# A change to a kernel

A Trainium2 kernel in raw Bass. Each change is traced through the code before it is run; then its result is given, and at the end why.

## The inputs

From the reference program:

~~~python
kernel_name = 'mk_perceiver_d2_seqx_r8_4eccc6'
~~~

The reference program's inputs, by name, type and shape:

~~~text
x: float32 [8, 32, 256]
ctx_2048: float32 [8, 512, 256]
mask_BxS2_bk0: bool [8, 512]
L0_attn_norm_w: float32 [256]
L0_attn_norm_b: float32 [256]
L0_attn_x_proj_w: float32 [256, 256]
L0_attn_dt_proj_w: float32 [256, 128]
L0_attn_dt_proj_b: float32 [256]
L0_attn_A_log: float32 [256, 64]
L0_attn_D_param: float32 [256]
L0_attn_out_proj_w: float32 [256, 256]
L0_ffn_gate_w: float32 [256, 64]
L0_ffn_bias: float32 [64]
L0_ffn_w_gate: float32 [64, 256, 96]
L0_ffn_w_up: float32 [64, 256, 96]
L0_ffn_w_down: float32 [64, 96, 256]
L0_ffn_ws_gate: float32 [256, 96]
L0_ffn_ws_up: float32 [256, 96]
L0_ffn_ws_down: float32 [96, 256]
L1_xattn_Wq: float32 [256, 256]
L1_xattn_bq: float32 [256]
L1_xattn_Wkv: float32 [256, 512]
L1_xattn_bkv: float32 [512]
L1_xattn_Wp: float32 [256, 256]
L1_xattn_bp: float32 [256]
L1_attn_W_in: float32 [1024, 256]
L1_attn_conv_w: float32 [512, 1, 4]
L1_attn_conv_b: float32 [512]
L1_attn_W_out: float32 [256, 512]
L1_attn_W_mlp1: float32 [1024, 256]
L1_attn_W_mlp2: float32 [256, 1024]
L1_ffn_gate_weight: float32 [16, 256]
L1_ffn_w_gate: float32 [16, 256, 176]
L1_ffn_w_up: float32 [16, 256, 176]
L1_ffn_w_down: float32 [16, 176, 256]
L1_ffn_ws_gate: float32 [256, 352]
L1_ffn_ws_up: float32 [256, 352]
L1_ffn_ws_down: float32 [352, 256]
~~~

## The kernel

This version passes the check below. Parts that the changes do not touch are left out, as marked.

~~~python
import concourse.bass as bass
from concourse import mybir
from contextlib import ExitStack
F32 = mybir.dt.float32
BF16 = mybir.dt.bfloat16
F16 = mybir.dt.float16
I16 = mybir.dt.int16
I32 = mybir.dt.int32
ALU = mybir.AluOpType
ACT = mybir.ActivationFunctionType
AX = mybir.AxisListType
ds = bass.ds
P = 128
B, L, D = 8, 32, 256
T = B * L
TC = T // P
KC = D // P
S = 512
# ... lines 19 to 25 left out
K_PARTS = 3
KPS = 2
# ... lines 28 to 30 left out
E0, K0, F0 = 64, 6, 96
G0, KG0 = 8, 4
CAP0 = 2 * (T * K0 // E0)
# ... lines 34 to 48 left out
        self.eng, self.sem, self.n = eng, sem, 0
# ... lines 50 to 100 left out
        nc.tensor.matmul(bank[:, 0:width * P].rearrange("p (a b) -> p a b", a=width), g["identb"][:, :], moving,
                         start=True, stop=True)
# ... lines 103 to 107 left out
        last = nc.tensor.matmul(out[:, j, :], g["onesb"][0:K_PARTS * 32, :], g["bias_rows"][:, cols], start=False, stop=True)
# ... lines 109 to 126 left out
    def sb(name, shape, dt=F32):
        return ctx.enter_context(nc.sbuf_tensor(name, shape, dt))
    def banks(name):
        return ctx.enter_context(nc.psum_tensor(name, [P, 8, 512], F32))
    def sem(name):
        return ctx.enter_context(nc.semaphore(name))
# ... lines 133 to 135 left out
    g["ident"] = sb("ident", [P, P])
    g["identb"] = sb("ident_bf16", [P, P], BF16)
    g["ones"] = sb("ones", [P, P])
    g["onesb"] = sb("ones_bf16", [P, P], BF16)
    g["before"] = sb("before_bf16", [P, P], BF16)
# ... lines 141 to 157 left out
def xattn0_stage(nc, d, g):
    ctx, sb, banks, sem = scope(nc)
    x, ident, identb = g["x"], g["ident"], g["identb"]
    with ctx:
# ... lines 162 to 175 left out
        ps = banks("a_psum")
# ... lines 177 to 202 left out
        with nc.Block() as block:
# ... lines 204 to 234 left out
            def _(dve):
                step = Steps(dve, chain)
                dve.wait_ge(bkv_in, 16)
                for q in range(K_PARTS):
                    src = ([bkv] + bias_rest)[q]
# ... lines 240 to 336 left out
def scan_stage(nc, d, g):
    ctx, sb, banks, sem = scope(nc)
    x, ident = g["x"], g["ident"]
    DCH = D // P
    NT = 4
# ... lines 342 to 346 left out
    with ctx:
# ... lines 348 to 369 left out
        ps = banks("b_psum")
# ... lines 371 to 405 left out
        out_psum = sem("b_out_psum")
# ... lines 407 to 419 left out
        with nc.Block() as block:
            @block.sync
            def _(sp):
# ... lines 423 to 429 left out
                src = d["c_scratch"].rearrange("(g n) t -> g (n t)", n=NT)
                for q in range(4):
                    part = slice(q * TILES // 4, (q + 1) * TILES // 4)
                    sp.dma_start(cb[:, part, :], src[part, :].partition_broadcast(P)).then_inc(cb_in, 16)
# ... lines 434 to 454 left out
            def _(dve):
# ... lines 456 to 473 left out
                nc.vector.tensor_scalar(sp_u, sp_e, 1.0, None, ALU.add).then_inc(spu_ready, 1)
# ... lines 475 to 485 left out
                nc.vector.tensor_tensor(dtT[:, :, :], sp_d, sp_relu, ALU.add).then_inc(dt_ready, 1)
# ... lines 487 to 492 left out
                def scan(m):
# ... lines 494 to 497 left out
                    nc.vector.tensor_tensor_scan(h[s][:, :], dA[s % 2][:, :], ps[:, 2 * (s % 2):2 * (s % 2) + 2, :]
                                                 .rearrange("p a b -> p (a b)"), 0.0, ALU.mult, ALU.add).then_inc(h_ready, 1)
                def pair(m, s):
                    dve.wait_ge(hc_ready, m + 1)
                    hv = h[s][:, :].rearrange("p (t n q) -> p t n q", t=TC, n=NT)
                    nc.vector.tensor_tensor(hv[:, :, 0:NT // 2], hv[:, :, 0:NT // 2], hv[:, :, NT // 2:NT],
                                            ALU.add).then_inc(pair_ready, 1)
# ... lines 505 to 512 left out
                dve.wait_ge(out_psum, 1)
                step(nc.vector.tensor_tensor(x[:, :, :], x[:, :, :], ps[:, 6:8, 0:D], ALU.add))
            @block.scalar
            def _(act):
# ... lines 517 to 541 left out
                def decay(c, n, m, s):
                    act.wait_ge(h_ready, m + (UN - 1))
                    out = dA[s % 2][:, :].rearrange("p (t n b l) -> p t n b l", t=TC, n=NT, l=L)
                    src = dtT[:, c, :].rearrange("p (t b l) -> p t b l", t=TC, l=L)[:, :, :, 1:L]
# ... lines 546 to 550 left out
                    if m == TILES + UN:
                        act.wait_ge(y_psum, 1)
                        nc.scalar.activation(yT[:, 0, :], ps[:, 4, 0:T], ACT.Copy).then_inc(yT_ready, 1)
                tiles_of(decay)
            @block.tensor
            def _(pe):
# ... lines 557 to 559 left out
                transpose_tokens(nc, ps[:, 1, :], z, ident).then_inc(zT_psum, 1)
# ... lines 561 to 587 left out
                for c in range(DCH):
                    last = nc.tensor.matmul(ps[:, 4 + c, 0:T], ident[:, :], zDT[:, c, :], start=True, stop=False,
                                            skip_group_check=True)
# ... lines 591 to 608 left out
                def sum_states(c, n, m, s):
# ... lines 610 to 616 left out
                    for j in range(NT // 2):
                        last = nc.tensor.matmul(ps[:, 4 + c, 0:T], ident[:, :], hv[:, j], start=False, stop=False,
                                                skip_group_check=True)
                    last.then_inc(y_added, 1)
                    if n == TILES - 1:
                        nc.tensor.matmul(ps[:, 4 + c, 0:T], g["zeros"][:, :], zDT[:, c, :], start=False, stop=True,
                                         skip_group_check=True).then_inc(y_psum, 1)
# ... lines 624 to 626 left out
                project(1).then_inc(out_psum, 1)
# ... lines 628 to 633 left out
def route1(nc, dve, step, r, sem_exp):
# ... lines 635 to 643 left out
    nc.vector.tensor_tensor(r.w[:, :, :], r.sel[:, :, :], r.ext[:, :, 0:E1], ALU.mult).then_inc(r.w_ready, 1)
class Space:
    pass
GRP = 4
NGRP = E0 // GRP
PAIRS = GRP // 2
SLOTS = GRP * CAP0
HALF = P // 2
# ... lines 652 to 655 left out
SPLIT_AT = 4
FAR = 4096.0
def load_experts0(sp, g, d, grp, s):
    sp.dma_start(g["w0"][s][:, 0:WGU0], d["w0gu"][grp]).then_inc(g["w0_in"][s], 16)
    sp.dma_start(g["w0"][s][0:F0, WGU0:SLOT0], d["w0dn"][grp]).then_inc(g["w0_in"][s], 16)
def route0(nc, step, r, sem_sel):
    step(nc.vector.tensor_tensor(r.ext[:, :, 0:E0], r.scores[:, :, :],
                                 r.bias[:, :].unsqueeze(1).to_broadcast([P, TC, E0]), ALU.add))
    per = E0 // G0
# ... lines 665 to 668 left out
    step(nc.vector.tensor_tensor(r.gext[:, :, 0:G0], r.m8[:, :, :, 0], r.m8[:, :, :, 1], ALU.add))
# ... lines 670 to 673 left out
    step(nc.vector.tensor_scalar(r.gneg[:, :, :], r.gmask[:, :, :], NEG, -NEG, ALU.mult, ALU.add))
    e4 = r.ext[:, :, 0:E0].rearrange("p t (q e) -> p t q e", q=G0)
    step(nc.vector.tensor_tensor(e4, e4, r.gmask[:, :, :].unsqueeze(3).to_broadcast([P, TC, G0, per]), ALU.mult))
    step(nc.vector.tensor_tensor(e4, e4, r.gneg[:, :, :].unsqueeze(3).to_broadcast([P, TC, G0, per]), ALU.add))
# ... lines 678 to 680 left out
    nc.vector.tensor_tensor(r.selb[:, :, :], r.rep[:, :, 0:E0], r.ext[:, :, 0:E0], ALU.not_equal).then_inc(sem_sel, 1)
    step(nc.vector.tensor_tensor(r.sel[:, :, :], r.rep[:, :, 0:E0], r.ext[:, :, 0:E0], ALU.not_equal))
    step(nc.vector.tensor_scalar(r.pos[:, :, :], r.sel[:, :, :], -FAR, FAR, ALU.mult, ALU.add))
def weigh0(nc, step, r, sem_w):
    step(nc.vector.tensor_tensor(r.w[:, :, :], r.sel[:, :, :], r.scores[:, :, :], ALU.mult))
    step(nc.vector.tensor_reduce(r.sum[:, :], r.w[:, :, :], AX.X, ALU.add))
    step(nc.vector.reciprocal(r.sum[:, :], r.sum[:, :]))
# ... lines 688 to 693 stand in the diff
    def sem(name):
        g["spent_late"].append(new_sem(name))
        return g["spent_late"][-1]
    x, ident = g["x"], g["ident"]
    XT, GU, AT, ST, OUT, ACC = range(6)
    with ctx:
        gate_w = sb("c_gate_w", [P, KC, E0])
        xn = sb("c_xn", [P, TC, D])
        xnT = sb("c_xnT", [P, KC, T])
        xp = [sb(f"c_xn_part{q}", [P, TC, D], BF16) for q in range(3)]
# ... lines 704 to 717 stand in the diff
        r = Space()
        r.scores = sb("c_scores", [P, TC, E0])
        r.ext = sb("c_ext", [P, TC, E0 + 8 - K0])
        r.rep = sb("c_rep", [P, TC, E0 + 8 - K0])
        r.sel = sb("c_sel", [P, TC, E0])
        r.selb = sb("c_selb", [P, TC, E0], BF16)
        r.w = sb("c_w", [P, TC, E0])
        r.pos = sb("c_pos", [P, TC, E0])
        r.top = sb("c_top", [P, TC, 8])
        r.sum = sb("c_sum", [P, TC])
        r.bias = sb("c_bias", [P, E0])
# ... lines 729 to 737 left out
        scale = sb("c_scale", [P, KPS * H])
        rscale = sb("c_rscale", [P, KPS * H])
        rest = g["early_rest"]
        ps = banks("c_psum")
        acc = [ps[:, ACC, t * D:(t + 1) * D] for t in range(TC)]
# ... lines 743 to 749 stand in the diff
        early_banks = [ps[:, 6 + s, :] for s in range(2)]
        kq_ready = sem("c_kq_ready")
        part0_ready = sem("c_part0_ready")
        krest_ready = sem("c_krest_ready")
        part1_ready = sem("c_part1_ready")
# ... lines 755 to 757 left out
        pads_ready = sem("c_pads_ready")
# ... lines 759 to 762 left out
        part_ready = sem("c_part_ready")
        rest_ready = sem("c_rest_ready")
# ... lines 765 to 768 left out
        shared_a_ready = sem("c_shared_a_ready")
        shared_aT_done = sem("c_shared_aT_done")
        shared_aT_ready = sem("c_shared_aT_ready")
        sel_ready = sem("c_sel_ready")
        w_ready = sem("c_w_ready")
# ... lines 774 to 780 stand in the diff
        silu_ready = sem("c_silu_ready")
        a_ready = sem("c_a_ready")
        aT_done = sem("c_aT_done")
        aT_ready = sem("c_aT_ready")
# ... lines 785 to 791 stand in the diff
            @block.sync
            def _(sp):
                sp.dma_start(gate_w[:, :, :], d["gatec"]).then_inc(small_in, 16)
                sp.dma_start(r.bias[:, :], d["bias0"]).then_inc(small_in, 16)
                load_context(sp, d, g, EARLY_PROJECTED - 1)
# ... lines 797 to 802 left out
                for grp in range(4, NGRP):
                    sp.wait_ge(down_done, grp - 3)
                    load_experts0(sp, g, d, grp, grp % 4)
            @block.gpsimd
            def _(pool):
                nc.gpsimd.memset(r.ext[:, :, E0:], NEG).then_inc(pads_ready, 1)
                nc.gpsimd.memset(r.gext[:, :, G0:], NEG).then_inc(pads_ready, 1)
# ... lines 810 to 817 stand in the diff
                pool.wait_ge(part_ready, 2)
                pool.wait_ge(rest_ready, 1)
                nc.gpsimd.tensor_tensor(xp[2][:, :, :], xr[:, :, :], xp[1][:, :, :], ALU.subtract).then_inc(part_ready, 1)
                for spent in g["spent"]:
# ... lines 822 to 836 stand in the diff
                        nc.gpsimd.tensor_tensor(rest[m % 2][:, :, :], g["early_k"][m][:, :, :], g["early_parts"][m][:, 0],
                                                ALU.subtract).then_inc(krest_ready, 1)
                    if at == 1 and 0 <= m < EARLY_PROJECTED:
                        pool.wait_ge(part1_ready, m + 1)
                        pool.wait_ge(krest_ready, m + 1)
                        nc.gpsimd.tensor_tensor(g["early_parts"][m][:, 2], rest[m % 2][:, :, :], g["early_parts"][m][:, 1],
                                                ALU.subtract).then_inc(g["early_split"], 1)
                pool.wait_ge(g["early_split"], EARLY_PROJECTED)
            @block.vector
            def _(dve):
                step = Steps(dve, chain)
                ln.vector(dve, step, xn, x, xn_ready)
                dve.wait_ge(pads_ready, 2)
                dve.wait_ge(small_in, 32)
                dve.wait_ge(scores_ready, 1)
                route0(nc, step, r, sel_ready)
                dve.wait_ge(count_done, 1)
                nc.vector.tensor_tensor(r.pos[:, :, :], r.pos[:, :, :], count_psum, ALU.add).then_inc(pos_ready, 1)
                dve.wait_ge(pos_ready, 1)
# ... lines 856 to 884 stand in the diff
                    axes = [P, KPS * H, HD]
                    if at == 0:
                        dve.wait_ge(g["early_read"], len(FIRST_HALVES) + len(SECOND_HALVES))
                        step(nc.vector.tensor_reduce(am[:, :], k3, AX.X, ALU.max, apply_absolute_value=True))
                        step(nc.vector.tensor_scalar(scale[:, :], am[:, :], 1.0 / 127.0, 1e-8, ALU.mult, ALU.max))
                        step(nc.vector.reciprocal(rscale[:, :], scale[:, :]))
                    else:
                        step(nc.vector.tensor_tensor(i3, k3, rscale[:, :].unsqueeze(2).to_broadcast(axes), ALU.mult))
                        nc.vector.tensor_tensor(k3, i3, scale[:, :].unsqueeze(2).to_broadcast(axes), ALU.mult).then_inc(kq_ready, 1)
                        dve.wait_ge(kq_ready, m + 1)
                def values_max(q):
                    cols = slice(q * D // 4, (q + 1) * D // 4)
# ... lines 897 to 902 stand in the diff
                                        ps[:, GU, 0:TC * GU0].rearrange("p (t f) -> p t f", t=TC)[:, :, F0:], ALU.mult)\
# ... lines 904 to 918 stand in the diff
                    elif 0 <= it - QUANTIZE_AT - 2 * EARLY_PROJECTED < 4:
                        values_max(it - QUANTIZE_AT - 2 * EARLY_PROJECTED)
                dve.wait_ge(added, NGRP)
                step(nc.vector.tensor_tensor(x[:, :, :], x[:, :, :], ps[:, ACC, :].rearrange("p (t c) -> p t c", t=TC), ALU.add))
            @block.scalar
            def _(act):
# ... lines 925 to 929 left out
                nc.scalar.activation(xnT[:, :, :], ps[:, OUT, :].rearrange("p (k t) -> p k t", k=KC),
                                     ACT.Copy).then_inc(xnT_ready, 1)
# ... lines 932 to 934 left out
                nc.scalar.activation(xp[0][:, :, :], xn[:, :, :], ACT.Copy).then_inc(part_ready, 1)
                act.preload_act_table(ACT.Silu)
                act.wait_ge(rest_ready, 1)
                nc.scalar.activation(xp[1][:, :, :], xr[:, :, :], ACT.Copy).then_inc(part_ready, 1)
                keep_half(nc, act, g, 7, early_banks[1])
                keep_half(nc, act, g, 8, early_banks[0])
                act.wait_ge(shared_done, 1)
# ... lines 942 to 948 stand in the diff
                        act.wait_ge(gu_done, grp - 1)
                    nc.scalar.activation(xT[grp % 2][:, :, 0:SLOTS], xt_psum, ACT.Copy).then_inc(xT_ready, 1)
# ... lines 951 to 963 stand in the diff
                def split1(m):
                    act.wait_ge(krest_ready, m + 1)
                    nc.scalar.activation(g["early_parts"][m][:, 1], rest[m % 2][:, :, :], ACT.Copy).then_inc(part1_ready, 1)
                for it in range(NGRP + 4):
                    if it < NGRP:
                        keep_gathered(it)
                    if it == 0:
# ... lines 971 to 980 stand in the diff
                    if at == 1 and 0 <= m < EARLY_PROJECTED:
                        split1(m)
            @block.tensor
            def _(pe):
# ... lines 985 to 995 left out
                transpose_tokens(nc, ps[:, OUT, :], xn, ident).then_inc(xnT_done, 1)
# ... lines 997 to 1009 left out
                for t in range(TC):
                    for u, part in ((0, gate_s), (1, up_s)):
                        at = t * GU0 + u * F0
# ... lines 1013 to 1016 left out
                nc.tensor.matmul(ps[:, ACC, :].rearrange("p (a b) -> p a b", a=4), g["zeros"][:, :],
                                 g["zeros"][:, :].unsqueeze(1).to_broadcast([P, 4, P]), start=True, stop=False,
                                 skip_group_check=True)
# ... lines 1020 to 1023 left out
                    last = nc.tensor.matmul(count_psum[:, t, :], g["before"][:, :], r.selb[:, t, :], start=(t == 0), stop=True)
                last.then_inc(count_done, 1)
                pe.wait_ge(part_ready, 3)
                pe.wait_ge(pos_ready, 1)
                def turn_shared():
                    pe.wait_ge(shared_a_ready, 1)
                    for t in range(TC):
                        last = nc.tensor.transpose(at_psum[:, t, :], shared_a[:, t, :], ident[:, :])
                    last.then_inc(shared_aT_done, 1)
                def down_shared():
                    pe.wait_ge(shared_aT_ready, 1)
                    for t in range(TC):
                        nc.tensor.matmul(acc[t], shared_aT[:, t, :], down_s, start=False, stop=False, skip_group_check=True)
                def gather(grp):
                    pe.wait_ge(pick_ready, grp + 1)
                    if grp >= 1:
                        pe.wait_ge(xT_ready, grp)
# ... lines 1041 to 1055 stand in the diff
                            for h in range(2):
                                e = 2 * q + h
                                last = nc.tensor.matmul(gu_psum[h * HALF:(h + 1) * HALF, q, :],
                                                        xT[grp % 2][:, k, e * CAP0:e * CAP0 + HALF], w[:, k, e, :],
# ... lines 1060 to 1066 stand in the diff
                        pe.wait_ge(shared_aT_ready, 1)
                    for q in range(PAIRS):
# ... lines 1069 to 1087 stand in the diff
                            last = nc.tensor.matmul(out_psum[h * HALF:(h + 1) * HALF, q, :],
                                                    aT[grp % 2][:, q, h * HALF:(h + 1) * HALF], w[:, 2 * q + h, :],
                                                    start=True, stop=True, skip_group_check=True)
# ... lines 1091 to 1102 stand in the diff
                        gather(it)
# ... lines 1104 to 1116 stand in the diff
                        add_back(it - 4)
def moe1_stage(nc, d, g):
    ctx, sb, banks, sem = scope(nc)
    x, ident, identb = g["x"], g["ident"], g["identb"]
    PARTS = K_PARTS * 32
    LAG = 2
    with ctx:
# ... lines 1124 to 1126 left out
        silu = [sb(f"f_silu{s}", [P, T]) for s in range(2)]
        prod = [sb(f"f_prod{s}", [P, T]) for s in range(2)]
        a = [sb(f"f_a{s}", [P, T]) for s in range(3)]
        wparts = sb("f_w_parts", [P, TC, PARTS], BF16)
        wrest = [sb(f"f_w_rest{q}", [P, TC, E1]) for q in range(K_PARTS - 1)]
# ... lines 1132 to 1143 left out
        ps = banks("f_psum")
# ... lines 1145 to 1148 left out
        acc = [ps[:, 6 + t, 0:D] for t in range(TC)]
# ... lines 1150 to 1153 left out
        pads_ready = sem("f_pads_ready")
# ... lines 1155 to 1158 left out
        r.w_ready = sem("f_w_ready")
        score_ready = sem("f_score_ready")
        max_ready = sem("f_max_ready")
        wpart_ready = sem("f_wpart_ready")
        wrest_ready = sem("f_wrest_ready")
# ... lines 1164 to 1169 left out
        a_ready = sem("f_a_ready")
        down_done = sem("f_down_done")
        acc_done = sem("f_acc_done")
        with nc.Block() as block:
# ... lines 1174 to 1177 left out
            def _(pool):
                nc.gpsimd.memset(r.ext[:, :, E1:], NEG).then_inc(pads_ready, 1)
                nc.gpsimd.memset(wparts[:, :, :], 0.0).then_inc(pads_ready, 1)
            @block.vector
            def _(dve):
# ... lines 1183 to 1185 left out
                def multiply(c):
                    dve.wait_ge(silu_ready, c + 1)
                    if c < SHARED1:
                        nc.vector.tensor_tensor(a[c % 3][:, :], silu[c % 2][:, :], up_psum[c % 2], ALU.mult).then_inc(a_ready, 1)
# ... lines 1190 to 1192 left out
                def weigh(c):
                    dve.wait_ge(prod_ready, c - SHARED1 + 1)
                    dve.wait_ge(spread_ready, c - SHARED1 + 1)
                    dve.wait_ge(down_done, c - 2)
                    nc.vector.tensor_tensor(a[c % 3][:, :], prod[c % 2][:, :], w_psum[c % 2], ALU.mult).then_inc(a_ready, 1)
                def split_weights():
                    for q in range(K_PARTS):
                        src = ([r.w] + wrest)[q][:, :, :]
                        own = wparts[:, :, 32 * q:32 * q + E1]
                        if q == 0:
                            dve.wait_ge(r.w_ready, 1)
                        else:
                            dve.wait_ge(wrest_ready, q)
                        nc.vector.tensor_copy(own, src).then_inc(wpart_ready, 1)
                        if q < K_PARTS - 1:
                            dve.wait_ge(wpart_ready, q + 1)
                            nc.vector.tensor_tensor(wrest[q][:, :, :], src, own, ALU.subtract).then_inc(wrest_ready, 1)
                dve.wait_ge(pads_ready, 2)
# ... lines 1211 to 1221 left out
            def _(act):
                ln.scalar(act)
                act.wait_ge(xnT_psum, 1)
                nc.scalar.activation(xnT[:, :, :], ps[:, 6, :].rearrange("p (k t) -> p k t", k=KC),
                                     ACT.Copy).then_inc(xnT_ready, 1)
# ... lines 1227 to 1230 left out
                for c in range(CHUNKS1):
                    act.wait_ge(gu_ready, c + 1)
                    if 2 <= c < SHARED1 + 2:
                        act.wait_ge(a_ready, c - 1)
                    elif c >= SHARED1 + 2:
                        act.wait_ge(prod_ready, c - SHARED1 - 1)
                    nc.scalar.activation(silu[c % 2][:, :], gate_psum[c % 2], ACT.Silu).then_inc(silu_ready, 1)
                    if c == SHARED1 - 1:
                        act.wait_ge(wT_done, 1)
                        nc.scalar.activation(wT[:, :], wT_psum, ACT.Copy).then_inc(wT_ready, 1)
            @block.tensor
            def _(pe):
                keep_warm(nc, g, ps[:, 7, :], 14)
                pe.wait_ge(xn_ready, 1)
                transpose_tokens(nc, ps[:, 6, :], xn, ident).then_inc(xnT_psum, 1)
# ... lines 1246 to 1252 left out
                def gate_up(c):
                    if c % LOAD1 == 0:
                        pe.wait_ge(g["w1_in"][c // LOAD1], 16)
                    if 2 <= c < SHARED1 + 2:
                        pe.wait_ge(a_ready, c - 1)
                    elif c >= SHARED1 + 2:
                        pe.wait_ge(prod_ready, c - SHARED1 - 1)
                    for u, out in ((0, gate_psum), (1, up_psum)):
                        for k in range(KC):
                            at = (u * KC + k) * P
# ... lines 1263 to 1265 left out
                def spread(c):
                    if c == SHARED1:
                        pe.wait_ge(wT_ready, 1)
                        pe.wait_ge(g["owner_ready"], K_PARTS + 1)
                    if c >= SHARED1 + 2:
                        pe.wait_ge(a_ready, c - 1)
                    nc.tensor.matmul(w_psum[c % 2], g["owner"][:, c - SHARED1, :], wT[:, :], start=True,
                                     stop=True).then_inc(spread_ready, 1)
                def turn_weights():
                    pe.wait_ge(wpart_ready, K_PARTS)
# ... lines 1276 to 1278 left out
                def down(c):
                    pe.wait_ge(a_ready, c + 1)
# ... lines 1281 to 1285 left out
                    if c < CHUNKS1 - 1:
                        last.then_inc(down_done, 1)
# ... lines 1288 to 1309 left out
PRODUCTS = ((0, 0), (0, 1), (0, 2), (1, 0), (1, 1), (2, 0))
# ... lines 1311 to 1340 left out
def load_keys(queue, d, dst, done, head, cols, rows=range(len(PRODUCTS))):
    parts = d["kT_scratch"].rearrange("(q c) n -> q c n", q=K_PARTS)
# ... lines 1343 to 1345 left out
def last_keys(queue, src, dst, done, head, rows=range(len(PRODUCTS))):
# ... lines 1347 to 1349 left out
def turn_queries(nc, g, flatb, heads):
    for n, hd in enumerate(heads):
        for t in range(TC):
            at = (n * TC + t) * P
# ... lines 1354 to 1362 left out
PART_SLOTS = 5
# ... lines 1364 to 1366 left out
def kv_stage(nc, d, g):
    ctx, sb, banks, sem = scope(nc)
    x, ident, identb = g["x"], g["ident"], g["identb"]
    STEPS = NKC // KPS
    KEYS = KPS * P
    FIRST = EARLY_PROJECTED
    with ctx:
# ... lines 1374 to 1378 left out
        parts = [sb(f"k_parts{s}", [P, K_PARTS, KPS, D], BF16) for s in range(PART_SLOTS)]
# ... lines 1380 to 1392 left out
        ps = banks("k_psum")
# ... lines 1394 to 1410 left out
        rest_ready = sem("k_rest_ready")
# ... lines 1412 to 1421 left out
        def slot(m):
# ... lines 1423 to 1428 left out
        def query_cols(part):
            rows = qs[:, :, :, 0:QROWS].rearrange("p t h (e j) -> p (t h) e j", j=len(PRODUCTS))
            own = [j for j, (pq, _) in enumerate(PRODUCTS) if pq == part]
            return rows[:, :, :, own[0]:own[-1] + 1]
        with nc.Block() as block:
# ... lines 1434 to 1444 left out
            def _(dve):
# ... lines 1446 to 1449 left out
                def quantize_keys(m):
# ... lines 1451 to 1460 left out
                    if nth(m) > 2:
                        dve.wait_ge(rest_ready, nth(m) - 2)
                    nc.vector.tensor_tensor(o3, i3, sc[:, :].unsqueeze(2).to_broadcast(axes), ALU.mult).then_inc(kq_ready, 1)
                axes = [P, TC * H, HD]
                f3, j3, q3 = (a[:, :, :].rearrange("p t (h e) -> p (t h) e", e=HD) for a in (qf, qi, qq))
                def project_queries():
                    dve.wait_ge(q_psum, 1)
                    nc.vector.scalar_tensor_tensor(qf[:, :, :], ps[:, 7, :].rearrange("p (t c) -> p t c", t=TC), HD ** -0.5,
                                                   bq[:, :].unsqueeze(1).to_broadcast([P, TC, D]), ALU.mult,
                                                   ALU.add).then_inc(q_read, 1)
# ... lines 1471 to 1584 left out
            def _(pe):
# ... lines 1586 to 1595 left out
                def turn(m):
                    src = g["early_parts"][m] if m < FIRST else parts[m % PART_SLOTS]
# ... lines 1598 to 1637 left out
def xattn1_stage(nc, d, g):
    ctx, sb, banks, sem = scope(nc)
    x, ident, identb = g["x"], g["ident"], g["identb"]
    QT = 4
    QUARTER = NK // QT
    CPQ = QUARTER // P
    APH = TC * QT
# ... lines 1645 to 1652 left out
    RING = tuple(j for j in BY_PE if j < 2) + ("values",) + tuple(j for j in BY_PE if j >= 2)
    TURN_BANK = 6
    with ctx:
# ... lines 1656 to 1679 left out
        back = sb("d_back_scale", [P, TC, D])
        oT = sb("d_oT", [P, KC, T])
        ps = banks("d_psum")
# ... lines 1683 to 1715 left out
        out_psum = sem("d_out_psum")
# ... lines 1717 to 1719 left out
        def quarter(m, j):
            slot = (m * APH + j) % 3
# ... lines 1722 to 1731 left out
        with nc.Block() as block:
# ... lines 1733 to 1930 left out
            def _(pe):
                pe.sem_inc(av_done, 2)
                def scores(m, j):
# ... lines 1934 to 1942 left out
                    for b in range(QUARTER // 512):
                        at = f * QUARTER + b * 512
# ... lines 1945 to 1947 left out
                def bank_free(m, use):
                    at = m * len(RING) + RING.index(use) - 2
                    while at >= 0:
                        back, before = at // len(RING), RING[at % len(RING)]
# ... lines 1952 to 2029 left out
def conv_stage(nc, d, g):
    ctx, sb, banks, sem = scope(nc)
    x, ident = g["x"], g["ident"]
    EC = INNER // P
    MC = MLP // P
    with ctx:
# ... lines 2036 to 2052 left out
        ps = banks("e_psum")
# ... lines 2054 to 2067 left out
        out_psum = sem("e_out_psum")
# ... lines 2069 to 2073 left out
        with nc.Block() as block:
            @block.sync
            def _(sp):
                for dst, name in ((conv, "conv"), (w_out, "w_outT"), (mlp1, "mlp1T"), (mlp2, "mlp2T")):
                    sp.dma_start(dst[:], d[name]).then_inc(weights_in, 16)
                for n in range(CHUNKS1 // LOAD1):
                    own = slice(n * LOAD1, (n + 1) * LOAD1)
# ... lines 2081 to 2086 left out
            def _(dve):
# ... lines 2088 to 2095 left out
                def convolve(c):
# ... lines 2097 to 2099 left out
                    acc = xc[:, c, :].rearrange("p (b l) -> p b l", l=L)
                    src = xz(c).rearrange("p (b l) -> p b l", l=L)
# ... lines 2102 to 2126 left out
            def _(act):
# ... lines 2128 to 2155 left out
                for q in range(K_PARTS):
                    rows_ = slice(32 * q, 32 * q + 32)
# ... lines 2158 to 2202 left out
    ctx, sb, banks, sem = scope(nc)
# ... lines 2204 to 2211 left out
    ctx, sb, banks, sem = scope(nc)
# ... lines 2213 to 2228 left out
def kernel(**inputs):
# ... lines 2230 to 2259 left out
    def units(name):
        def columns(w):
            own = np.pad(i[f"L1_ffn_ws_{w}"], ((0, 0), (0, SHARED1 * P - i[f"L1_ffn_ws_{w}"].shape[1])))
            a = np.concatenate([own, i[name + w].transpose(1, 0, 2).reshape(D, E1 * F1)], axis=1)
            return a.reshape(KC, P, CHUNKS1, P).transpose(1, 2, 0, 3).reshape(P, CHUNKS1, KC * P)
        own = np.pad(i["L1_ffn_ws_down"], ((0, SHARED1 * P - i["L1_ffn_ws_down"].shape[0]), (0, 0)))
# ... lines 2266 to 2294 left out
    d["c_scratch"] = nc.dram_tensor("c_scratch", (N, T), F32).ap()
    d["kT_scratch"] = nc.dram_tensor("kT_scratch", (3, D, NK), BF16).ap()
# ... lines 2297 to 2299 left out
~~~

## The check

Each version is built for the chip and then run in the instruction-level simulator with its race detector on. The run must end, and the outputs must be finite and agree with the reference within bounds. A version can fail by a data race, a semaphore race, a deadlock, NaN or inf, wrong values, a read of memory that it has not written, or a refusal by the build. The simulator fills memory that was never written with NaN and refuses most reads of bytes that still belong to an earlier tile.

## Change 1, to the kernel above

~~~diff
--- before.py
+++ after.py
@@ -688,6 +688,16 @@
     step(nc.vector.tensor_scalar(r.sum[:, :], r.sum[:, :], SCALE0, None, ALU.mult))
     nc.vector.tensor_tensor(r.w[:, :, :], r.w[:, :, :], r.sum[:, :].unsqueeze(2).to_broadcast([P, TC, E0]),
                             ALU.mult).then_inc(sem_w, 1)
+def split_weights(nc, dve, w, parts, rests, part_ready, rest_ready):
+    for q in range(K_PARTS):
+        src = ([w] + rests)[q]
+        if q:
+            dve.wait_ge(rest_ready, q)
+        nc.vector.tensor_copy(parts[q], src).then_inc(part_ready, 1)
+        if q < K_PARTS - 1:
+            dve.wait_ge(part_ready, q + 1)
+            nc.vector.tensor_tensor(rests[q], src, parts[q], ALU.subtract).then_inc(rest_ready, 1)
+BACKS = 5
 def moe0_stage(nc, d, g):
     ctx, sb, banks, new_sem = scope(nc)
     g["spent_late"] = []
@@ -704,14 +714,17 @@
         xr = sb("c_xn_rest", [P, TC, D])
         slot_i = sb("c_slot_i", [P, CAP0], I32)
         slot = sb("c_slot", [P, CAP0])
-        pick = [sb(f"c_pick{s}", [P, TC, GRP, CAP0], BF16) for s in range(3)]
-        pickw = [sb(f"c_pick_weighed{s}", [P, TC, GRP, HALF]) for s in range(2)]
+        pick = [sb(f"c_pick{s}", [P, TC, GRP, HALF], BF16) for s in range(3)]
         xT = [sb(f"c_gatheredT{s}", [P, KC, SLOTS + HALF - CAP0]) for s in range(2)]
         silu = [sb(f"c_silu{s}", [P, PAIRS, F0]) for s in range(2)]
         a = [sb(f"c_a{s}", [P, PAIRS, F0]) for s in range(2)]
         aT = [sb(f"c_aT{s}", [F0, PAIRS, P]) for s in range(2)]
-        back = [sb(f"c_back{s}", [P, PAIRS, T]) for s in range(3)]
-        out = [sb(f"c_out{s}", [P, PAIRS, D]) for s in range(2)]
+        back = [sb(f"c_back{s}", [P, PAIRS, T], BF16) for s in range(BACKS)]
+        out = [sb(f"c_out_parts{s}", [P, K_PARTS, PAIRS, D], BF16) for s in range(2)]
+        out_rest = [sb(f"c_out_rest{s}", [P, PAIRS, D]) for s in range(2)]
+        wparts = sb("c_w_parts", [P, TC, E0, K_PARTS], BF16)
+        wrest = [sb(f"c_w_rest{q}", [P, TC, E0]) for q in range(K_PARTS - 1)]
+        wslot = [sb(f"c_w_slot{s}", [P, PAIRS]) for s in range(4)]
         shared_silu = sb("c_shared_silu", [P, TC, F0])
         shared_a = sb("c_shared_a", [P, TC, F0])
         shared_aT = sb("c_shared_aT", [F0, TC, P])
@@ -743,7 +756,8 @@
         xt_psum = ps[:, XT, 0:KC * SLOTS].rearrange("p (k s) -> p k s", k=KC)
         gu_psum = ps[:, GU, 0:PAIRS * GU0].rearrange("p (q f) -> p q f", q=PAIRS)
         at_psum = ps[0:F0, AT, 0:PAIRS * P].rearrange("p (q s) -> p q s", q=PAIRS)
-        st_psum = ps[:, ST, :].rearrange("p (q t) -> p q t", q=PAIRS)
+        st_psum = ps[:, ST, 0:T].bitcast(BF16).rearrange("p (q t) -> p q t", q=PAIRS)
+        ws_psum = ps[:, ST, T:T + 2 * PAIRS * K_PARTS].rearrange("p (q h n) -> p q h n", q=PAIRS, n=K_PARTS)
         out_psum = ps[:, OUT, :].rearrange("p (q c) -> p q c", q=PAIRS)
         logits_psum = ps[:, ST, 0:TC * E0].rearrange("p (t e) -> p t e", t=TC)
         count_psum = ps[:, XT, 0:TC * E0].rearrange("p (t e) -> p t e", t=TC)
@@ -774,7 +788,9 @@
         count_done = sem("c_count_done")
         pos_ready = sem("c_pos_ready")
         pick_ready = sem("c_pick_ready")
-        pickw_ready = sem("c_pickw_ready")
+        wpart_ready = sem("c_wpart_ready")
+        wrest_ready = sem("c_wrest_ready")
+        wslot_ready = sem("c_wslot_ready")
         gather_done = sem("c_gather_done")
         xT_ready = sem("c_xT_ready")
         gu_done = sem("c_gu_done")
@@ -785,7 +801,10 @@
         back_done = sem("c_back_done")
         back_ready = sem("c_back_ready")
         down_done = sem("c_down_done")
-        out_ready = sem("c_out_ready")
+        out0_ready = sem("c_out0_ready")
+        out_rest_ready = sem("c_out_rest_ready")
+        out1_ready = sem("c_out1_ready")
+        out2_ready = sem("c_out2_ready")
         added = sem("c_added")
         consts = g["const_sem"]
         with nc.Block() as block:
@@ -810,8 +829,9 @@
                 nc.gpsimd.iota(slot_i[:, :], [[1, CAP0]], base=0, channel_multiplier=0).then_inc(slots_ready, 1)
                 pool.wait_ge(slots_ready, 1)
                 nc.gpsimd.tensor_copy(slot[:, :], slot_i[:, :]).then_inc(slots_ready, 1)
+                for s in range(3):
+                    nc.gpsimd.memset(pick[s][:, :, :, CAP0:], 0.0).then_inc(pads_ready, 1)
                 for s in range(2):
-                    nc.gpsimd.memset(pickw[s][:, :, :, CAP0:], 0.0).then_inc(pads_ready, 1)
                     nc.gpsimd.memset(xT[s][:, :, SLOTS:], 0.0).then_inc(pads_ready, 1)
                 pool.wait_ge(part_ready, 1)
                 nc.gpsimd.tensor_tensor(xr[:, :, :], xn[:, :, :], xp[0][:, :, :], ALU.subtract).then_inc(rest_ready, 1)
@@ -822,15 +842,14 @@
                     pool.sem_clear(spent)
                 pool.wait_ge(g["early_read"], len(FIRST_HALVES))
                 nc.gpsimd.tensor_copy(g["v"][:, 0:2 * KPS, :], g["early_v"]).then_inc(g["early_v_copied"], 1)
-                pool.wait_ge(w_ready, 1)
-                for grp in range(NGRP):
-                    pool.wait_ge(pick_ready, grp + 1)
-                    if grp >= 2:
-                        pool.wait_ge(back_done, grp - 1)
-                    nc.gpsimd.tensor_tensor(pickw[grp % 2][:, :, :, 0:CAP0], pick[grp % 3][:, :, :, :],
-                                            r.w[:, :, grp * GRP:(grp + 1) * GRP].unsqueeze(3).to_broadcast([P, TC, GRP, CAP0]),
-                                            ALU.mult).then_inc(pickw_ready, 1)
-                    m, at = divmod(grp - SPLIT_AT, 2)
+                def split_out2(grp):
+                    s = grp % 2
+                    pool.wait_ge(out1_ready, grp + 1)
+                    nc.gpsimd.tensor_tensor(out[s][:, 2], out_rest[s][:, :, :], out[s][:, 1], ALU.subtract).then_inc(out2_ready, 1)
+                for it in range(NGRP + 4):
+                    if it >= 4:
+                        split_out2(it - 4)
+                    m, at = divmod(it - SPLIT_AT, 2)
                     if at == 0 and 0 <= m < EARLY_PROJECTED:
                         pool.wait_ge(part0_ready, m + 1)
                         pool.wait_ge(kq_ready, m + 1)
@@ -856,29 +875,35 @@
                 dve.wait_ge(slots_ready, 2)
                 def choose(grp):
                     if grp >= 3:
-                        dve.wait_ge(gather_done, grp - 2)
-                        dve.wait_ge(pickw_ready, grp - 2)
+                        dve.wait_ge(back_done, grp - 2)
                     for t in range(TC):
                         last = nc.vector.tensor_tensor(
-                            pick[grp % 3][:, t, :, :], slot[:, :].unsqueeze(1).to_broadcast([P, GRP, CAP0]),
+                            pick[grp % 3][:, t, :, 0:CAP0], slot[:, :].unsqueeze(1).to_broadcast([P, GRP, CAP0]),
                             r.pos[:, t, grp * GRP:(grp + 1) * GRP].unsqueeze(2).to_broadcast([P, GRP, CAP0]), ALU.is_equal)
                     last.then_inc(pick_ready, 1)
                 def multiply(grp):
                     dve.wait_ge(silu_ready, grp + 1)
                     if grp >= 2:
                         dve.wait_ge(aT_done, grp - 1)
-                    nc.vector.tensor_tensor(a[grp % 2][:, :, :], silu[grp % 2][:, :, :], gu_psum[:, :, F0:],
-                                            ALU.mult).then_inc(a_ready, 1)
+                    dve.wait_ge(wslot_ready, 2 * grp + 2)
+                    for q in range(PAIRS):
+                        nc.vector.scalar_tensor_tensor(a[grp % 2][:, q, :], silu[grp % 2][:, q, :], wslot[grp % 4][:, q:q + 1],
+                                                       gu_psum[:, q, F0:], ALU.mult, ALU.mult).then_inc(a_ready, 1)
                 def keep_back(grp):
                     dve.wait_ge(back_done, grp + 1)
-                    if grp >= 3:
-                        dve.wait_ge(added, grp - 2)
-                    nc.vector.tensor_copy(back[grp % 3][:, :, :], st_psum).then_inc(back_ready, 1)
-                def keep_out(grp):
-                    dve.wait_ge(down_done, grp + 1)
+                    if grp >= BACKS:
+                        dve.wait_ge(added, grp - BACKS + 1)
+                    nc.vector.tensor_copy(back[grp % BACKS][:, :, :], st_psum).then_inc(back_ready, 1)
+                    for h in range(2):
+                        rows_ = slice(h * HALF, (h + 1) * HALF)
+                        nc.vector.tensor_reduce(wslot[grp % 4][rows_, :], ws_psum[rows_, :, h, :], AX.X,
+                                                ALU.add).then_inc(wslot_ready, 1)
+                def split_out(grp):
+                    s = grp % 2
+                    dve.wait_ge(out0_ready, grp + 1)
                     if grp >= 2:
-                        dve.wait_ge(added, grp - 1)
-                    nc.vector.tensor_copy(out[grp % 2][:, :, :], out_psum).then_inc(out_ready, 1)
+                        dve.wait_ge(out2_ready, grp - 1)
+                    nc.vector.tensor_tensor(out_rest[s][:, :, :], out_psum, out[s][:, 0], ALU.subtract).then_inc(out_rest_ready, 1)
                 def quantize_keys(m, at):
                     k3 = g["early_k"][m][:, :, :].rearrange("p c (h e) -> p (c h) e", e=HD)
                     i3 = ki[:, :, :].rearrange("p c (h e) -> p (c h) e", e=HD)
@@ -897,6 +922,7 @@
                     dve.wait_ge(g["early_v_copied"], 1)
                     step(nc.vector.tensor_reduce(g["vam"][:, cols], g["v"][:, 0:EARLY_PROJECTED * KPS, cols]
                                                  .rearrange("p c n -> p n c"), AX.X, ALU.max, apply_absolute_value=True))
+                dve.wait_ge(pads_ready, 7)
                 choose(0)
                 dve.wait_ge(shared_silu_ready, 1)
                 nc.vector.tensor_tensor(shared_a[:, :, :], shared_silu[:, :, :],
@@ -904,15 +930,18 @@
                   .then_inc(shared_a_ready, 1)
                 choose(1)
                 weigh0(nc, step, r, w_ready)
+                dve.wait_ge(w_ready, 1)
+                split_weights(nc, dve, r.w[:, :, :], [wparts[:, :, :, q] for q in range(K_PARTS)],
+                              [rest_[:, :, :] for rest_ in wrest], wpart_ready, wrest_ready)
                 for it in range(NGRP + 4):
                     if it + 2 < NGRP:
                         choose(it + 2)
+                    if it < NGRP:
+                        keep_back(it)
                     if 1 <= it <= NGRP:
                         multiply(it - 1)
-                    if 2 <= it <= NGRP + 1:
-                        keep_back(it - 2)
                     if 3 <= it <= NGRP + 2:
-                        keep_out(it - 3)
+                        split_out(it - 3)
                     m, at = divmod(it - QUANTIZE_AT, 2)
                     if 0 <= m < EARLY_PROJECTED:
                         quantize_keys(m, at)
@@ -942,7 +971,7 @@
                 nc.scalar.activation(shared_silu[:, :, :],
                                      ps[:, GU, 0:TC * GU0].rearrange("p (t f) -> p t f", t=TC)[:, :, 0:F0],
                                      ACT.Silu).then_inc(shared_silu_ready, 1)
-                act.wait_ge(pads_ready, 6)
+                act.wait_ge(pads_ready, 7)
                 def keep_gathered(grp):
                     act.wait_ge(gather_done, grp + 1)
                     if grp >= 2:
@@ -951,13 +980,21 @@
                 def gate(grp):
                     act.wait_ge(gu_done, grp + 1)
                     if grp >= 2:
-                        act.wait_ge(a_ready, grp - 1)
+                        act.wait_ge(a_ready, 2 * grp - 2)
                     nc.scalar.activation(silu[grp % 2][:, :, :], gu_psum[:, :, 0:F0], ACT.Silu).then_inc(silu_ready, 1)
                 def keep_aT(grp):
                     act.wait_ge(aT_done, grp + 1)
                     if grp >= 2:
                         act.wait_ge(down_done, grp - 1)
                     nc.scalar.activation(aT[grp % 2][:, :, :], at_psum, ACT.Copy).then_inc(aT_ready, 1)
+                def split_out0(grp):
+                    act.wait_ge(down_done, grp + 1)
+                    if grp >= 2:
+                        act.wait_ge(added, grp - 1)
+                    nc.scalar.activation(out[grp % 2][:, 0], out_psum, ACT.Copy).then_inc(out0_ready, 1)
+                def split_out1(grp):
+                    act.wait_ge(out_rest_ready, grp + 1)
+                    nc.scalar.activation(out[grp % 2][:, 1], out_rest[grp % 2][:, :, :], ACT.Copy).then_inc(out1_ready, 1)
                 def split0(m):
                     act.wait_ge(kq_ready, m + 1)
                     nc.scalar.activation(g["early_parts"][m][:, 0], g["early_k"][m][:, :, :], ACT.Copy).then_inc(part0_ready, 1)
@@ -971,10 +1008,14 @@
                         act.wait_ge(shared_aT_done, 1)
                         nc.scalar.activation(shared_aT[:, :, :], at_psum, ACT.Copy).then_inc(shared_aT_ready, 1)
                         keep_half(nc, act, g, 9, early_banks[1])
+                    if it >= 4:
+                        split_out1(it - 4)
                     if 1 <= it <= NGRP:
                         gate(it - 1)
                     if 2 <= it <= NGRP + 1:
                         keep_aT(it - 2)
+                    if 3 <= it <= NGRP + 2:
+                        split_out0(it - 3)
                     m, at = divmod(it - SPLIT_AT, 2)
                     if at == 0 and 0 <= m < EARLY_PROJECTED:
                         split0(m)
@@ -1041,15 +1082,15 @@
                     for k in range(KC):
                         for t in range(TC):
                             for q in range(3):
-                                last = nc.tensor.matmul(xt_psum[:, k, :], xp[q][:, t, k * P:(k + 1) * P],
-                                                        pick[grp % 3][:, t, :, :].rearrange("p e s -> p (e s)"),
+                                last = nc.tensor.matmul(xt_psum[:, k, :].rearrange("p (e s) -> p e s", s=CAP0),
+                                                        xp[q][:, t, k * P:(k + 1) * P], pick[grp % 3][:, t, :, 0:CAP0],
                                                         start=(t == 0 and q == 0), stop=(t == TC - 1 and q == 2))
                     last.then_inc(gather_done, 1)
                 def gate_up(grp):
                     pe.wait_ge(g["w0_in"][grp % 4], 32 * (grp // 4 + 1))
                     pe.wait_ge(xT_ready, grp + 1)
                     if grp >= 1:
-                        pe.wait_ge(a_ready, grp)
+                        pe.wait_ge(a_ready, 2 * grp)
                     w = g["w0"][grp % 4][:, 0:WGU0].rearrange("p (k e f) -> p k e f", k=KC, e=GRP)
                     for q in range(PAIRS):
                         for k in range(KC):
@@ -1060,7 +1101,7 @@
                                                         start=(k == 0), stop=(k == KC - 1), skip_group_check=True)
                     last.then_inc(gu_done, 1)
                 def turn(grp):
-                    pe.wait_ge(a_ready, grp + 1)
+                    pe.wait_ge(a_ready, 2 * grp + 2)
                     if grp >= 1:
                         pe.wait_ge(aT_ready, grp)
                     else:
@@ -1069,19 +1110,26 @@
                         last = nc.tensor.transpose(at_psum[:, q, :], a[grp % 2][:, q, :], ident[:, :])
                     last.then_inc(aT_done, 1)
                 def turn_back(grp):
-                    pe.wait_ge(pickw_ready, grp + 1)
-                    if grp >= 1:
-                        pe.wait_ge(back_ready, grp)
+                    if grp == 0:
+                        pe.wait_ge(wpart_ready, K_PARTS)
+                    else:
+                        pe.wait_ge(wslot_ready, 2 * grp)
+                    def pair(q, t):
+                        return pick[grp % 3][:, t, 2 * q:2 * q + 2, :].rearrange("p e s -> p (e s)")
                     for q in range(PAIRS):
                         for t in range(TC):
-                            last = nc.tensor.transpose(st_psum[:, q, t * P:(t + 1) * P],
-                                                       pickw[grp % 2][:, t, 2 * q:2 * q + 2, :].rearrange("p e s -> p (e s)"),
-                                                       ident[:, :])
+                            nc.tensor.transpose(st_psum[:, q, t * P:(t + 1) * P], pair(q, t), g["identb"][:, :])
+                    for q in range(PAIRS):
+                        own = slice(grp * GRP + 2 * q, grp * GRP + 2 * q + 2)
+                        for t in range(TC):
+                            last = nc.tensor.matmul(ws_psum[:, q].rearrange("p h n -> p (h n)"), pair(q, t),
+                                                    wparts[:, t, own, :].rearrange("p h n -> p (h n)"), start=(t == 0),
+                                                    stop=(t == TC - 1), skip_group_check=True)
                     last.then_inc(back_done, 1)
                 def down(grp):
                     pe.wait_ge(aT_ready, grp + 1)
                     if grp >= 1:
-                        pe.wait_ge(out_ready, grp)
+                        pe.wait_ge(out_rest_ready, grp)
                     w = g["w0"][grp % 4][0:F0, WGU0:SLOT0].rearrange("p (e c) -> p e c", e=GRP)
                     for q in range(PAIRS):
                         for h in range(2):
@@ -1091,12 +1139,13 @@
                     last.then_inc(down_done, 1)
                 def add_back(grp):
                     pe.wait_ge(back_ready, grp + 1)
-                    pe.wait_ge(out_ready, grp + 1)
+                    pe.wait_ge(out2_ready, grp + 1)
                     for q in range(PAIRS):
                         for t in range(TC):
-                            last = nc.tensor.matmul(acc[t], back[grp % 3][:, q, t * P:(t + 1) * P], out[grp % 2][:, q, :],
-                                                    start=False, stop=(grp == NGRP - 1 and q == PAIRS - 1),
-                                                    skip_group_check=True)
+                            for n in range(K_PARTS):
+                                last = nc.tensor.matmul(acc[t], back[grp % BACKS][:, q, t * P:(t + 1) * P], out[grp % 2][:, n, q, :],
+                                                        start=False, skip_group_check=True,
+                                                        stop=(grp == NGRP - 1 and q == PAIRS - 1 and n == K_PARTS - 1))
                     last.then_inc(added, 1)
                 for it in range(NGRP + 4):
                     if it < NGRP:
@@ -1104,13 +1153,14 @@
                     if it == 0:
                         turn_shared()
                         project_second(9)
+                    if it < NGRP:
+                        turn_back(it)
                     if 1 <= it <= NGRP:
                         gate_up(it - 1)
                     if it == 1:
                         down_shared()
                     if 2 <= it <= NGRP + 1:
                         turn(it - 2)
-                        turn_back(it - 2)
                     if 3 <= it <= NGRP + 2:
                         down(it - 3)
                     if 4 <= it <= NGRP + 3:
~~~

### Trace

1. Hunks in order:
 - Adds `split_weights` and `BACKS = 5`.
 - Buffers: `pick` widened to HALF, `pickw` removed, `back` bf16 ×5, `out` in bf16 parts ×2; adds `out_rest`, `wparts`, `wrest`, `wslot`.
 - Bank ST: `st_psum` is bf16 over fp32 columns 0:256, `ws_psum` columns 256:268.
 - Semaphores: `pickw_ready` and `out_ready` go; `wpart`, `wrest`, `wslot`, `out0`, `out_rest`, `out1`, `out2` come.
 - Pool: three pick pad memsets, the weighing loop removed, `split_out2` added.
 - DVE: new waits in `choose`, `multiply` in two instructions, `keep_back` earlier with reduces, `split_out`.
 - ACT: pads 7, `a_ready` doubled, `split_out0/1`.
 - PE: strided gather operand, doubled `a_ready`, `turn_back` moved to trip `it`, three-part `add_back`.

2. Constants and space. CAP0 = 2*(256*6//64) = 48, HALF 64, SLOTS 192, NGRP 16. Removed bytes per partition: pick 2304, pickw 4096, back 6144, out 4096 = 16640. Added: pick 3072, back 5120, out 6144, out_rest 4096, wparts 768, wrest 1024, wslot 32 = 20256. Growth is 3616 B; the whole total cannot be formed. Semaphores grow by five net, total also unseen.

3. Pads. `r.ext` and `r.gext` give 2, three picks give 5, two xT give 7. DVE runs `dve.wait_ge(pads_ready, 7)` before `choose(0)`, and ACT waits for 7. The pool reaches its five memsets before `part_ready`, so neither wait blocks the pool. Columns 48:64 of pick are never overwritten by `choose`, which writes 0:CAP0. PE reads them only after DVE increments that follow the wait. Initialised.

4. Weights. `weigh0` increments `w_ready`; DVE waits for 1. q=0 copies w to part 0 (wpart 1), waits, subtracts (wrest 1); q=1 waits wrest 1, copies, waits wpart 2, subtracts (wrest 2); q=2 waits 2 and copies (wpart 3). Every same-engine read after write has a wait. `turn_back(0)` waits for 3. Three bf16 parts keep fp32 precision nearly whole.

5. Does early `turn_back(0)` overwrite logits in ST columns 0:128 before they are read? `wpart_ready` 3 comes after DVE's `wait_ge(scores_ready, 1)` and `route0`; the logits reader itself is left out, but r.scores derives from them. That chain orders it.

6. ST contents. Transposes: bf16 pick pair [128,128] times `identb`, output bf16, unit step and even length, so each pair fills an aligned word, which the Trainium skill's PSUM page requires for correct placement. 2*256 bf16 fill 1024 bytes = fp32 columns 0:256. Weight matmul: stationary [128 tokens, 128 slots], moving `wparts[:, t, own, :]` = 2*3 = 6 columns, output 6 columns at 256+6q. Start at t=0 clears the bank's bits. Does q=1's start hurt q=0? Group q=0 has ended at t=1, and only bits are cleared, not data. The transposes come before every ws group. No partial sum is lost.

7. Reduce. For h=0 rows 0:64 take `ws_psum[rows_, :, h, :]` = [64,2,3], reduced to [64,2] in `wslot[grp % 4]`; h=1 likewise for rows 64:128. Rows of expert 2q+h match weight column h. Pad rows sum to 0, so `a` there is 0 even though gate_up's 64-column read overlaps the next expert's slots. Weighting before the linear down product equals weighting afterwards.

8. `scalar_tensor_tensor`: silu SBUF, scalar [P,1] SBUF, one PSUM input gu; legal. RAW on wslot: `multiply(0)` at trip 1 waits 2, `multiply(15)` waits 32, the final count of `keep_back(15)`. wslot slot reuse four groups later follows the read on DVE, a strict FIFO.

9. `a_ready` doubled. `gate(2)` waits 2 = `multiply(0)` complete; `gate_up(1)` waits 2; `turn(0)` waits 2 and `turn(15)` 32. No printed wait keeps the old scale.

10. Pick reuse. `choose(3)` at DVE trip 1 waits back_done 1; gather(0) and turn_back(0) both read slot 0, gather first, and PE matmuls complete in order per the Trainium skill's TensorE page. `choose(15)` waits 13, `turn_back(12)`, same slot 0. Removing the pool reader removes the need for `pickw_ready`.

11. ST reuse. `turn_back(1)` waits wslot 2: both reduces done, and the earlier `tensor_copy` on the same FIFO with its drain also done. `turn_back(15)` waits 30. Only DVE reads this bank in the loop, so no collision.

12. back slots. `keep_back(5)` waits added 1, releasing slot 0 after `add_back(0)`; `keep_back(15)` waits 11, `add_back(10)`. Correct.

13. Output split. ACT `split_out0(g)` waits down_done g+1 and reads OUT; DVE reads OUT only after out0_ready g+1; PE `down(g+1)` waits out_rest_ready g+1. The three engines never meet in the bank. Slots: `split_out0(2)` waits added 1, covering parts 0, 1 and, through out1, pool's part 2. `out_rest` at g=2 waits out2 1, which follows both its ACT and pool readers. The pool subtract reads SBUF only. DVE subtract has one PSUM input.

14. Deadlock, trips 0 to 1. PE gather(0), shared work, turn_back(0) need DVE choose(0), shared_a, split_weights, none needing PE's later work. DVE keep_back(0) gets back_done 1. Trip 1: gather(1) needs xT 1, turn_back(1) needs wslot 2, gate_up(0), ACT gate(0), DVE multiply(0). Progresses.

15. Trip 4. PE: turn_back(4) needs wslot 8 from DVE trip 3; down(1) needs out_rest 1 from DVE trip 3; add_back(0) needs out2 1, from pool trip 4, from ACT `split_out1(0)`, placed before gate(3). ACT gate(3), keep_aT(2), split_out0(1) need PE work before add_back(0) and, for gate(3), `a_ready` 4 from DVE trip 2. DVE split_out(1) gets out0 2. Trip 5: keep_back(5) needs added 1, already issued by PE trip 4. No cycle.

16. Pool's early-key work in the same loop. QUANTIZE_AT is left out. ACT `split0(0)` at trip 4 waits kq 1; it sits after split_out0(1), so DVE can finish trip 4. Old DVE multiply at trip 5 already needed ACT's next gate, so kq 1 arrives by DVE trip 4. Pool trip 4 then ends; trip 5 does split_out2(1) after ACT's split_out1(1), then part1 from ACT `split1(0)`, which needs only krest 1 from pool trip 4. The pattern shifts by 2 per m and holds.

17. Tail. Trips 16 to 19: split_out reaches g=15 at 18, split_out1/split_out2/add_back(15) at 19, added = 16 matches DVE's last wait. `stop` lands on the last n=2 of q=1. Gather output [128,4,48] matches its moving shape; add_back operands are both bf16 and start=False continues the zeroed ACC.

18. No fault stands. The riskiest new access is `turn_back` writing ST while DVE drains both its regions; `pe.wait_ge(wslot_ready, 2 * grp)` closes it. Remaining doubt is unseen SBUF and semaphore room. The forecast is a pass.

Verdict before the run: it passes the check (chance of passing: 87 in 100).

### Result

The version passed the check. It also gave the right result on a Trainium2 chip.

## Why change 1 passed

A near version failed with a data race:

~~~text
RaceCondition: Single-core race (core 0)
WRITE(c_w_slot0) without proper synchronization with prior op READ(c_w_slot0) which is DVE instruction #213, but this WRITE is only synchronized with DVE instructions through #212.
[cut]
~~~

From that version to this one:

~~~diff
--- before.py
+++ after.py
@@ -725,5 +725,5 @@
         wparts = sb("c_w_parts", [P, TC, E0, K_PARTS], BF16)
         wrest = [sb(f"c_w_rest{q}", [P, TC, E0]) for q in range(K_PARTS - 1)]
-        wslot = [sb(f"c_w_slot{s}", [P, PAIRS]) for s in range(2)]
+        wslot = [sb(f"c_w_slot{s}", [P, PAIRS]) for s in range(4)]
         shared_silu = sb("c_shared_silu", [P, TC, F0])
         shared_a = sb("c_shared_a", [P, TC, F0])
@@ -888,5 +888,5 @@
                     dve.wait_ge(wslot_ready, 2 * grp + 2)
                     for q in range(PAIRS):
-                        nc.vector.scalar_tensor_tensor(a[grp % 2][:, q, :], silu[grp % 2][:, q, :], wslot[grp % 2][:, q:q + 1],
+                        nc.vector.scalar_tensor_tensor(a[grp % 2][:, q, :], silu[grp % 2][:, q, :], wslot[grp % 4][:, q:q + 1],
                                                        gu_psum[:, q, F0:], ALU.mult, ALU.mult).then_inc(a_ready, 1)
                 def keep_back(grp):
@@ -897,5 +897,5 @@
                     for h in range(2):
                         rows_ = slice(h * HALF, (h + 1) * HALF)
-                        nc.vector.tensor_reduce(wslot[grp % 2][rows_, :], ws_psum[rows_, :, h, :], AX.X,
+                        nc.vector.tensor_reduce(wslot[grp % 4][rows_, :], ws_psum[rows_, :, h, :], AX.X,
                                                 ALU.add).then_inc(wslot_ready, 1)
                 def split_out(grp):
@@ -1115,10 +1115,13 @@
                     else:
                         pe.wait_ge(wslot_ready, 2 * grp)
+                    def pair(q, t):
+                        return pick[grp % 3][:, t, 2 * q:2 * q + 2, :].rearrange("p e s -> p (e s)")
                     for q in range(PAIRS):
                         for t in range(TC):
-                            pair = pick[grp % 3][:, t, 2 * q:2 * q + 2, :].rearrange("p e s -> p (e s)")
-                            nc.tensor.transpose(st_psum[:, q, t * P:(t + 1) * P], pair, g["identb"][:, :])
-                            own = slice(grp * GRP + 2 * q, grp * GRP + 2 * q + 2)
-                            last = nc.tensor.matmul(ws_psum[:, q].rearrange("p h n -> p (h n)"), pair,
+                            nc.tensor.transpose(st_psum[:, q, t * P:(t + 1) * P], pair(q, t), g["identb"][:, :])
+                    for q in range(PAIRS):
+                        own = slice(grp * GRP + 2 * q, grp * GRP + 2 * q + 2)
+                        for t in range(TC):
+                            last = nc.tensor.matmul(ws_psum[:, q].rearrange("p h n -> p (h n)"), pair(q, t),
                                                     wparts[:, t, own, :].rearrange("p h n -> p (h n)"), start=(t == 0),
                                                     stop=(t == TC - 1), skip_group_check=True)
~~~

The easiest place to break was the reuse of `wslot`. `keep_back(grp)` rewrites a slot that an earlier `multiply` read on the same engine, so the order must come through a wait or an explicit drain.

With two slots, `keep_back(2)` rewrites slot 0 after `back_done` 3. That increment comes from `turn_back(2)`, which waited for `wslot_ready` 4, the second reduce of `keep_back(1)`. On DVE `multiply(0)` comes just after that reduce, and PE waits for its `a_ready` 2 only in `gate_up(1)`, issued after `turn_back(2)`. This fits the message: synchronised through #212, likely that reduce, with #213 likely the first read in `multiply(0)`.

`wslot[grp % 4]` moves the rewrite of slot 0 to `keep_back(4)`. Its `back_done` 5 follows `gate_up(1)` and `pe.wait_ge(a_ready, 2 * grp)` with value 2. The rule, from the message, is that DVE queue order alone does not order a write after a read.

The near version also put a bf16 transpose between the two matmuls of each `ws_psum` group. By the Trainium skill's PSUM page a 2-byte transpose clears the bank's bits, so the t=1 matmul would overwrite the t=0 sum on a chip (not run). Here all transposes come before the groups.

The trace in hindsight. The forecast was right, but the `wslot` reuse was closed by a wrong cause. Step 8: "wslot slot reuse four groups later follows the read on DVE, a strict FIFO". The message rejects that ground. The true chain for slot 0 is `a_ready` 2, `gate_up(1)`, `turn_back(4)`, `back_done` 5, `keep_back(4)`; for `keep_back(15)` it is `a_ready` 24, `gate_up(12)`, `back_done` 16. Step 18 then ranked another access as riskiest.

Step 6 decided the PSUM part correctly: "The transposes come before every ws group." The byte, semaphore and trip counts recount as written. Steps 2, 5 and 16 rested on left-out totals, the logits reader and `QUANTIZE_AT`; the pass settles space, semaphore room and deadlock for this version.

To carry over. When a raw Bass change rotates a small buffer written and read on DVE, trace a semaphore chain from the last read to the rewrite, since queue order does not satisfy the race detector. When 2-byte transposes share a PSUM bank with an accumulation group, check that none falls between the group's matmuls.
